# A change to a kernel

A Trainium2 kernel in raw Bass. Each change is traced through the code before it is run; then its result is given, and at the end why.

## The inputs

The reference program's inputs, by name, type and shape:

~~~text
x: float32 [32, 512, 56, 56]
L0_conv_fc_w: float32 [32, 512]
L0_conv_abn_g: float32 [32]
L0_conv_abn_b: float32 [32]
L0_conv_abn_m: float32 [32]
L0_conv_abn_v: float32 [32]
L0_conv_ch_w: float32 [512, 32]
L0_conv_ch_b: float32 [512]
L0_conv_fl_w: float32 [512, 32]
L0_conv_fl_b: float32 [512]
L0_conv_kn_w: float32 [4, 32]
L0_conv_kn_b: float32 [4]
L0_conv_weight: float32 [4, 512, 512]
L0_conv_bn_g: float32 [512]
L0_conv_bn_b: float32 [512]
L0_conv_bn_m: float32 [512]
L0_conv_bn_v: float32 [512]
~~~

## The kernel

This version passes the check below.

~~~python
import concourse.bass as bass
from concourse import mybir
from contextlib import ExitStack
P = 128
GROUP = 16
HIDDEN = 32
KERNELS = 4
CHUNKS = 7
RING = 2 * CHUNKS
BANKS = 7
X_SCALE = 256.0
W_TOP = 2.0 ** 15
GN_EPS = 1e-5
BN_EPS = 1e-5
def columns(ct):
    sizes = [("fc", ct * HIDDEN), ("heads", (2 * ct + KERNELS) * (HIDDEN + 1)),
             ("bn_v", ct), ("abn_v", HIDDEN), ("abn_g", HIDDEN), ("abn_b", HIDDEN), ("abn_m", HIDDEN),
             ("bn_g", ct), ("bn_b", ct), ("bn_m", ct), ("ident", P)]
    at, where = 0, {}
    for name, n in sizes:
        where[name] = (at, at + n)
        at += n
    return where, at
class Turn:
    def __init__(self, engine, i):
        self.engine, self.i, self.known = engine, i, {}
    def at(self, per_turn, c):
        if isinstance(self.i, int):
            return self.i * per_turn + c
        if per_turn not in self.known:
            self.known[per_turn] = self.engine.snap(self.i * per_turn)
        return self.known[per_turn] + c
def build(nc, x, wt, par, out):
    f32, f16 = mybir.dt.float32, mybir.dt.float16
    ALU, ACT, AX = mybir.AluOpType, mybir.ActivationFunctionType, mybir.AxisListType
    B, C, HW = x.shape
    CT = C // P
    COLS = HW // CHUNKS
    TURNS = B // 2
    HEADS = 2 * CT + KERNELS
    where, n_par = columns(CT)
    x_d = x.rearrange("b (t p) n -> b p t n", p=P)
    out_d = out.rearrange("b (t p) n -> b p t n", p=P)
    ctx = ExitStack()
    with ctx:
        def sb(name, shape, dt=f32):
            return ctx.enter_context(nc.sbuf_tensor(name, shape, dt))
        def sem(name):
            return ctx.enter_context(nc.semaphore(name))
        xs = sb("x_ring", [P, 2, CT, HW])
        xn = sb("x_norm", [P, 2, CT, COLS])
        xhi = sb("x_hi", [P, 2, CT, COLS], f16)
        xlo = sb("x_lo", [P, 2, CT, COLS], f16)
        y = sb("y", [P, 2, CT, COLS])
        w = sb("weight", [P, CT, KERNELS, CT, P])
        mix = sb("mixed_weight", [P, CT, CT, P])
        whi = sb("w_hi", [P, 2, CT, CT, P], f16)
        wlo = sb("w_lo", [P, 2, CT, CT, P], f16)
        pa = sb("params", [P, n_par])
        ones = sb("ones", [P, P])
        bst = sb("chunk_stats", [P, 2, CT, CHUNKS, 6])
        SQ = 32
        mv = sb("mean_var", [P, SQ // 2, 2])
        turned = sb("turned_mean_var", [P, SQ])
        group_sum = sb("group_sums", [P, 2, SQ // GROUP])
        back = sb("group_mean_rows", [P, 2, SQ // GROUP, GROUP])
        away = sb("turned_deviation", [P, SQ])
        spread = sb("turned_spread", [P, SQ])
        grouped = sb("group_mean_var", [P, 2, SQ // 2, 2])
        gm = sb("group_mean", [P, CT])
        dev = sb("mean_deviation", [P, CT])
        ve = sb("var_eps", [P, CT])
        ln = sb("ln_var", [P, CT])
        r0 = sb("rstd_guess", [P, CT])
        tmp = sb("newton", [P, CT])
        rstd = sb("rstd", [P, CT])
        nscale = sb("norm_scale", [P, 2, CT])
        nbias = sb("norm_bias", [P, 2, CT])
        pooled = sb("pooled", [P, CT])
        fcp = sb("fc_pooled", [P, CT, HIDDEN])
        fcs = sb("fc_sums", [P, HIDDEN])
        hid = sb("hidden", [P, HIDDEN + 1])
        prod = sb("head_products", [P, HEADS, HIDDEN + 1])
        fca = sb("fc_scaled", [P, CT, HIDDEN])
        hbias = sb("hidden_bias", [P, HIDDEN])
        z = sb("logits", [P, HEADS])
        kmax = sb("kernel_max", [P, 1])
        ez = sb("exp_logits", [P, HEADS])
        sig = sb("sigmoids", [P, 2 * CT])
        ksum = sb("kernel_sum", [P, 1])
        katt = sb("kernel_att", [P, KERNELS])
        catt = sb("channel_att_scaled", [P, CT])
        oscale = sb("out_scale", [P, 2, CT])
        V36 = CT + HIDDEN
        v_all = sb("bn_vars", [P, V36])
        ln_all = sb("bn_ln", [P, V36])
        r_all = sb("bn_guess", [P, V36])
        t_all = sb("bn_newton", [P, V36])
        rs_all = sb("bn_rstd", [P, V36])
        inv = sb("bn_scale", [P, CT])
        arow = sb("abn_scale", [P, HIDDEN])
        obias = sb("out_bias", [P, CT])
        wsum = sb("weight_abs_sums", [P, CT])
        wsum1 = sb("weight_abs_sum", [P, 1])
        wtop = sb("weight_top", [1, 1])
        wall = sb("weight_top_all", [P, 1])
        wscale = sb("weight_scale", [P, 1])
        acc = [ctx.enter_context(nc.psum_tensor(f"product_{k}", [P, 512], f32)) for k in range(BANKS)]
        small = ctx.enter_context(nc.psum_tensor("small", [P, 512], f32))
        hid_p = small[:, 256:256 + HIDDEN]
        top_row, top_all = small[0:1, 64:64 + P], small[:, 200:201]
        BLOCK_W = KERNELS * CT * P
        xn_free = xn[:, :, :, :].rearrange("p a t n -> p (a t n)")[:, 0:BLOCK_W]
        xhi0 = whi[:, 1].rearrange("p o t c -> p (o t c)")[:, 0:CT * COLS].rearrange("p (t n) -> p t n", t=CT)
        xlo0 = wlo[:, 1].rearrange("p o t c -> p (o t c)")[:, 0:CT * COLS].rearrange("p (t n) -> p t n", t=CT)
        xn0 = y[:, 1]
        awake = ones[:, :].bitcast(f16)
        def by_block(tile):
            return tile[:, :, :, :].rearrange("p o t c -> p o (t c)")
        def p_(name):
            return pa[:, where[name][0]:where[name][1]]
        def ring(slot):
            u, n = divmod(slot, CHUNKS)
            return xs[:, u, :, n * COLS:(n + 1) * COLS]
        params_in = sem("params_in")
        weight_in = [sem(f"weight_in_{o}") for o in range(CT)]
        piece_in = [sem(f"piece_in_{j}") for j in range(4 * CT)]
        tile_stats = sem("tile_stats")
        chunk_in = [sem(f"chunk_in_{k}") for k in range(RING)]
        chunk_out = [sem(f"chunk_out_{k}") for k in range(RING)]
        order = sem("vector_order")
        stats_done = sem("stats_done")
        wsum_ready = sem("wsum_ready")
        catt_ready = sem("catt_ready")
        oscale_ready = sem("oscale_ready")
        first_w_ready = sem("first_w_ready")
        wtop_ready = sem("wtop_ready")
        const_ready = sem("const_ready")
        means_ready = sem("means_ready")
        mv_clear = sem("mv_clear")
        var_ready = sem("var_ready")
        norm_ready = sem("norm_ready")
        pooled_ready = sem("pooled_ready")
        logits_ready = sem("logits_ready")
        att_ready = sem("att_ready")
        mix_ready = sem("mix_ready")
        first_mix_ready = sem("first_mix_ready")
        wlo_ready = sem("wlo_ready")
        lo_ready = sem("lo_ready")
        add_done = sem("add_done")
        ln_ready = sem("ln_ready")
        guess_ready = sem("guess_ready")
        exp_ready = sem("exp_ready")
        mix0_ready = sem("mix0_ready")
        whi_ready = sem("whi_ready")
        abs_done = sem("abs_done")
        first_whi_ready = sem("first_whi_ready")
        xn_ready = sem("xn_ready")
        hi_ready = sem("hi_ready")
        evac_done = sem("evac_done")
        bn_order = sem("bn_order")
        bn_vars_ready = sem("bn_vars_ready")
        bn_guess_ready = sem("bn_guess_ready")
        bn_ready = sem("bn_ready")
        fca_ready = sem("fca_ready")
        xn0_ready = sem("xn0_ready")
        first_hi_ready = sem("first_hi_ready")
        first_mix0_ready = sem("first_mix0_ready")
        residual_in = sem("residual_in")
        tail_biased = sem("tail_biased")
        tail_done = [sem(f"tail_done_{t}") for t in range(CT)]
        tail_out = [sem(f"tail_out_{t}") for t in range(CT)]
        mm_done = sem("mm_done")
        top_moved = sem("top_moved")
        hid_done = sem("hid_done")
        block = ctx.enter_context(nc.Block())
        NORM_AHEAD, SPLIT_AHEAD = 2, 1
        EARLY_ADDS = CHUNKS
        PIECES = [(0, 0, 1), (0, 1, 3), (0, 3, 5), (0, 5, 7), (1, 0, 2), (1, 2, 4), (1, 4, 6), (1, 6, 7),
                  (2, 0, 1), (2, 1, 3), (2, 3, 5), (2, 5, 7), (3, 0, 2), (3, 2, 4), (3, 4, 6), (3, 6, 7)]
        @block.sync
        def _(sp):
            def load(b, slot):
                n = slot % CHUNKS
                sp.dma_start(ring(slot), x_d[b, :, :, n * COLS:(n + 1) * COLS]).then_inc(chunk_in[slot], 16)
            for j, (t, n, end) in enumerate(PIECES):
                cols = slice(n * COLS, end * COLS)
                sp.dma_start(xs[:, 0, t, cols], x_d[0, :, t, cols]).then_inc(piece_in[j], 16)
            sp.dma_start(pa[:, :], par).then_inc(params_in, 16)
            for o in range(CT):
                sp.dma_start(w[:, o], wt[:, o]).then_inc(weight_in[o], 16)
            for slot in range(CHUNKS, RING):
                load(1, slot)
            def refill(s):
                if s < 2:
                    sp.wait_ge(first_hi_ready, CT * (s + 1))
                if s == 0:
                    sp.wait_ge(xn0_ready, CT)
                else:
                    sp.wait_ge(xn_ready, s + 1)
                load(2, s)
            def product_alone(s):
                sp.wait_ge(evac_done, BANKS + CT * (s + 1))
                sp.dma_start(out_d[0, :, :, s * COLS:(s + 1) * COLS], y[:, s % 2]).then_inc(chunk_out[s], 16)
            def first_half():
                refill(0)
                refill(1)
                refill(2)
                product_alone(0)
                product_alone(1)
                for s in range(3, CHUNKS):
                    refill(s)
                    product_alone(s - 1)
                product_alone(CHUNKS - 1)
            def body(i, last, first=False):
                turn = Turn(sp, i)
                if first:
                    first_half()
                for s in range(EARLY_ADDS if first else 0, RING - 1 if last else RING):
                    n = s % CHUNKS
                    b = 2 * i + s // CHUNKS
                    sp.wait_ge(add_done, turn.at(2 * RING, 4 + 2 * (s + 1)))
                    sp.dma_start(out_d[b, :, :, n * COLS:(n + 1) * COLS], ring(s)).then_inc(chunk_out[s], 16)
                    if not last:
                        sp.wait_ge(chunk_out[s], turn.at(16, 16))
                        load(b + 2, s)
            body(0, False, True)
            with sp.Fori(1, TURNS - 1) as i:
                body(i, False)
            body(TURNS - 1, True)
            for t in range(CT):
                sp.wait_ge(tail_done[t], 1)
                sp.dma_start(out_d[B - 1, :, t, (CHUNKS - 1) * COLS:], ring(RING - 1)[:, t]).then_inc(tail_out[t], 16)
            for s in range(RING):
                sp.wait_ge(chunk_out[s], 16 * (TURNS if s < RING - 1 else TURNS - 1))
            for t in range(CT):
                sp.wait_ge(tail_out[t], 16)
        @block.scalar
        def _(act):
            def norm(turn, f, t, fresh=False):
                u = f // CHUNKS % 2
                if t == 0:
                    act.wait_ge(norm_ready, turn.at(2, f // CHUNKS + 1))
                    if not fresh:
                        act.wait_ge(lo_ready, turn.at(RING, f - 1))
                ins = nc.scalar.activation(xn[:, f % 2, t], ring(f % RING)[:, t], ACT.Identity,
                                           bias=nbias[:, u, t:t + 1], scale=nscale[:, u, t:t + 1])
                if t == CT - 1:
                    ins.then_inc(xn_ready, 1)
            def split(turn, f):
                act.wait_ge(xn_ready, turn.at(RING, f + 1))
                nc.scalar.activation(xhi[:, f % 2], xn[:, f % 2], ACT.Copy).then_inc(hi_ready, 1)
            def evacuate(turn, s, t, first):
                k = 4 * s + t
                u = s // CHUNKS
                act.wait_ge(mm_done, turn.at(4 * RING, k + 1))
                if first and s < 2 + EARLY_ADDS:
                    if s >= 2 and t == 0:
                        act.wait_ge(chunk_out[s - 2], 16)
                elif t % 2 == 0:
                    act.wait_ge(add_done, turn.at(2 * RING, 2 * s + t // 2 + 1))
                nc.scalar.activation(y[:, s % 2, t], acc[k % BANKS][:, 0:COLS], ACT.Identity,
                                     bias=obias[:, t:t + 1], scale=oscale[:, u, t:t + 1]).then_inc(evac_done, 1)
            def guess(turn, b):
                act.wait_ge(var_ready, turn.at(2, b + 1))
                nc.scalar.activation(ln[:, :], ve[:, :], ACT.Ln).then_inc(ln_ready, 1)
                act.wait_ge(ln_ready, turn.at(2, b + 2))
                nc.scalar.activation(r0[:, :], ln[:, :], ACT.Exp, scale=-0.5).then_inc(guess_ready, 1)
            def exponentials(turn, b):
                act.wait_ge(logits_ready, turn.at(2, b + 1))
                nc.scalar.activation(ez[:, :], z[:, :], ACT.Exp, scale=-1.0).then_inc(exp_ready, 1)
            def first_mix(turn, b):
                act.wait_ge(att_ready, turn.at(2, b + 1))
                if b or not isinstance(turn.i, int):
                    act.wait_ge(wlo_ready, turn.at(2, b))
                nc.scalar.activation(by_block(mix), w[:, :, 0].rearrange("p o t c -> p o (t c)"), ACT.Copy,
                                     scale=katt[:, 0:1]).then_inc(mix0_ready, 1)
            def split_weight(turn, b):
                act.wait_ge(mix_ready, turn.at(2, b))
                for t in range(CT):
                    nc.scalar.activation(whi[:, b % 2, :, t], mix[:, :, t], ACT.Copy,
                                         scale=catt[:, t:t + 1]).then_inc(whi_ready, 1)
            def top(o):
                act.wait_ge(weight_in[o], 16)
                if o:
                    act.wait_ge(abs_done, o)
                nc.scalar.activation(xn_free, w[:, o].rearrange("p k t c -> p (k t c)"), ACT.Abs,
                                     accum_out=wsum[:, o:o + 1]).then_inc(abs_done, 1)
            def first_hi(s, t):
                if s == 0 and t == 0:
                    act.wait_ge(norm_ready, 1)
                nc.scalar.activation(xhi0[:, t] if s == 0 else xhi[:, 1, t], ring(s)[:, t], ACT.Identity,
                                     bias=nbias[:, 0, t:t + 1], scale=nscale[:, 0, t:t + 1]).then_inc(first_hi_ready, 1)
            def mix_first(o):
                if o == 1:
                    act.wait_ge(att_ready, 1)
                nc.scalar.activation(mix[:, o], w[:, o, 0], ACT.Copy,
                                     scale=katt[:, 0:1]).then_inc(first_mix0_ready, 1)
            def weight_hi(o):
                if o == 0:
                    act.wait_ge(catt_ready, 1)
                act.wait_ge(first_mix_ready, o + 1)
                for t in range(CT):
                    nc.scalar.activation(whi[:, 0, o, t], mix[:, o, t], ACT.Copy,
                                         scale=catt[:, t:t + 1]).then_inc(first_whi_ready, 1)
            act.preload_act_table_set("natural_log_exp_and_others")
            act.sem_inc(evac_done, BANKS)
            act.sem_inc(ln_ready, 1)
            act.sem_inc(guess_ready, 1)
            act.sem_inc(whi_ready, CT)
            act.sem_inc(mix0_ready, 1)
            act.sem_inc(xn_ready, 1)
            act.sem_inc(hi_ready, 2)
            start = Turn(act, 0)
            act.wait_ge(bn_vars_ready, 1)
            nc.scalar.activation(ln_all[:, :], v_all[:, :], ACT.Ln).then_inc(bn_guess_ready, 1)
            act.wait_ge(bn_guess_ready, 1)
            nc.scalar.activation(r_all[:, :], ln_all[:, :], ACT.Exp, scale=-0.5).then_inc(bn_guess_ready, 1)
            guess(start, 0)
            top(0)
            top(1)
            exponentials(start, 0)
            top(2)
            mix_first(1)
            first_hi(0, 0)
            top(3)
            mix_first(2)
            first_hi(0, 1)
            first_hi(0, 2)
            first_hi(0, 3)
            weight_hi(0)
            weight_hi(1)
            for t in range(CT):
                first_hi(1, t)
            mix_first(3)
            weight_hi(2)
            weight_hi(3)
            act.wait_ge(abs_done, CT)
            for t in range(CT):
                norm(start, 1, t, True)
            for t in range(CT):
                norm(start, 2, t, True)
            split(start, 2)
            act.wait_ge(oscale_ready, 1)
            def body(i, last, first=False):
                turn = Turn(act, i)
                early = {"guess": (3, 3), "exp": (4, 2), "mix": (4, 2), "split": (5, 3)}
                usual = {"guess": (3, 0), "exp": (4, 0), "mix": (4, 1), "split": (5, 2)}
                for s in range(RING):
                    n, b = s % CHUNKS, s // CHUNKS + 1
                    prepare = not (last and b == 2)
                    at = early if first and b == 1 else usual
                    for t in range(CT):
                        if t == 0 and not (first and s < 2) and not (last and s + SPLIT_AHEAD >= RING):
                            split(turn, s + SPLIT_AHEAD)
                        if not (last and s == RING - 1):
                            evacuate(turn, s, t, first)
                        if last and s == RING - 2:
                            nc.scalar.activation(ring(s + 1)[:, t], ring(s + 1)[:, t], ACT.Identity,
                                                 bias=obias[:, t:t + 1]).then_inc(tail_biased, 1)
                        if not (first and s == 0) and not (last and s + NORM_AHEAD >= RING):
                            norm(turn, s + NORM_AHEAD, t)
                        if prepare:
                            if (n, t) == at["guess"]:
                                guess(turn, b)
                            if (n, t) == at["exp"]:
                                exponentials(turn, b)
                            if (n, t) == at["mix"]:
                                first_mix(turn, b)
                            if (n, t) == at["split"]:
                                split_weight(turn, b)
            body(0, False, True)
            with act.Fori(1, TURNS - 1) as i:
                body(i, False)
            body(TURNS - 1, True)
        @block.vector
        def _(dve):
            done = [0]
            def step(ins):
                done[0] += 1
                ins.then_inc(order, 1)
            def after(turn, younger=0):
                dve.wait_ge(order, turn.at(2 * STEPS, done[0] - younger))
            STEPS = 28 + CT
            def stats(turn, f, t):
                if t == 0:
                    loads_before = f // RING + (1 if f % RING >= CHUNKS else 0)
                    dve.wait_ge(chunk_in[f % RING], turn.at(16, 16 * loads_before))
                ins = nc.vector.bn_stats(bst[:, f // CHUNKS % 2, t, f % CHUNKS], ring(f % RING)[:, t])
                if t == CT - 1:
                    ins.then_inc(stats_done, 1)
            def piece_stats(j):
                t, n, end = PIECES[j]
                dve.wait_ge(piece_in[j], 16)
                for n in range(n, end):
                    ins = nc.vector.bn_stats(bst[:, 0, t, n], ring(n)[:, t])
                    if t == CT - 1:
                        ins.then_inc(stats_done, 1)
                    elif n == CHUNKS - 1:
                        ins.then_inc(tile_stats, 1)
                if end < CHUNKS:
                    return
                if t == CT - 1:
                    stats_complete(start, 0)
                else:
                    dve.wait_ge(tile_stats, t + 1)
                    if t == 0:
                        dve.wait_ge(mv_clear, 2)
                ins = nc.vector.bn_aggr(mv[:, t], bst[:, 0, t].rearrange("p c k -> p (c k)"))
                if t == CT - 1:
                    ins.then_inc(means_ready, 1)
            def split(turn, f):
                dve.wait_ge(hi_ready, turn.at(RING, f + 1))
                nc.vector.tensor_tensor(xlo[:, f % 2], xn[:, f % 2], xhi[:, f % 2], ALU.subtract).then_inc(lo_ready, 1)
            def add(turn, s, half):
                dve.wait_ge(evac_done, turn.at(4 * RING, BANKS + 4 * s + 2 * half + 2))
                two = slice(2 * half, 2 * half + 2)
                nc.vector.tensor_tensor(ring(s)[:, two], ring(s)[:, two], y[:, s % 2, two], ALU.add).then_inc(add_done, 1)
            def newton(turn, r, guess_, v, t):
                step(nc.vector.tensor_tensor(t, guess_, guess_, ALU.mult))
                after(turn)
                step(nc.vector.tensor_tensor(t, t, v, ALU.mult))
                after(turn)
                step(nc.vector.tensor_scalar(t, t, -0.5, 1.5, ALU.mult, ALU.add))
                after(turn)
                step(nc.vector.tensor_tensor(r, guess_, t, ALU.mult))
                after(turn)
            def stats_complete(turn, b):
                dve.wait_ge(stats_done, turn.at(RING, CHUNKS * (b + 1)))
            def channel_means(turn, b):
                for t in range(CT):
                    ins = nc.vector.bn_aggr(mv[:, t], bst[:, b % 2, t].rearrange("p c k -> p (c k)"))
                ins.then_inc(means_ready, 1)
            def halves(tile):
                return tile.rearrange("p (g c) -> p g c", c=GROUP)
            def group_mean(turn, b):
                dve.wait_ge(means_ready, turn.at(2, b + 1))
                step(nc.vector.transpose(turned[:, :], mv[:, :, :].rearrange("p t k -> p (t k)")))
                after(turn)
                step(nc.vector.reduce_sum(group_sum[:, 0], halves(turned[:, :]), AX.X))
                after(turn)
                step(nc.vector.tensor_scalar(back[:, 0], group_sum[:, 0].unsqueeze(2).to_broadcast([P, SQ // GROUP, GROUP]),
                                             1.0 / GROUP, None, ALU.mult))
                after(turn)
            def group_var(turn, b):
                step(nc.vector.tensor_tensor(away[:, :], turned[:, :], back[:, 0].rearrange("p g c -> p (g c)"), ALU.subtract))
                after(turn)
                step(nc.vector.tensor_tensor(spread[:, :], away[:, :], away[:, :], ALU.mult))
                after(turn)
                step(nc.vector.reduce_sum(group_sum[:, 1], halves(spread[:, :]), AX.X))
                after(turn)
                step(nc.vector.tensor_scalar(back[:, 1], group_sum[:, 1].unsqueeze(2).to_broadcast([P, SQ // GROUP, GROUP]),
                                             1.0 / GROUP, None, ALU.mult))
                after(turn)
                step(nc.vector.transpose(grouped[:, :, :, :].rearrange("p j t k -> p (j t k)"),
                                         back[:, :, :, :].rearrange("p j g c -> p (j g c)")))
                after(turn)
                nc.vector.scalar_tensor_tensor(out=ve[:, :], in0=grouped[:, 0, 0:CT, 1], scalar=GN_EPS,
                                               in1=grouped[:, 1, 0:CT, 0], op0=ALU.add,
                                               op1=ALU.add).then_inc(var_ready, 1)
                step(nc.vector.tensor_tensor(dev[:, :], mv[:, 0:CT, 0], grouped[:, 0, 0:CT, 0], ALU.subtract))
                step(nc.vector.tensor_copy(gm[:, :], grouped[:, 0, 0:CT, 0]))
            def norms(turn, b):
                u = b % 2
                dve.wait_ge(guess_ready, turn.at(2, b + 2))
                newton(turn, rstd[:, :], r0[:, :], ve[:, :], tmp[:, :])
                step(nc.vector.tensor_tensor(pooled[:, :], dev[:, :], rstd[:, :], ALU.mult))
                step(nc.vector.tensor_scalar(nscale[:, u], rstd[:, :], X_SCALE, None, ALU.mult))
                after(turn, 1)
                step(nc.vector.tensor_tensor(fcp[:, :, :], fca[:, :, :],
                                             pooled[:, :].unsqueeze(2).to_broadcast([P, CT, HIDDEN]), ALU.mult))
                after(turn)
                nc.vector.tensor_reduce(fcs[:, :], fcp[:, :, :].rearrange("p t a -> p a t"), AX.X,
                                        ALU.add).then_inc(pooled_ready, 1)
                nc.vector.scalar_tensor_tensor(out=nbias[:, u], in0=gm[:, :], scalar=-1.0, in1=nscale[:, u],
                                               op0=ALU.mult, op1=ALU.mult).then_inc(norm_ready, 1)
            def logits(turn, b):
                dve.wait_ge(hid_done, turn.at(2, b + 1))
                step(nc.vector.tensor_tensor(hid[:, 0:HIDDEN], hid_p, hbias[:, :], ALU.add))
                after(turn)
                step(nc.vector.scalar_tensor_tensor(out=prod[:, :, :],
                                                    in0=hid[:, :].unsqueeze(1).to_broadcast([P, HEADS, HIDDEN + 1]),
                                                    scalar=0.0, in1=p_("heads").rearrange("p (j a) -> p j a", a=HIDDEN + 1),
                                                    op0=ALU.max, op1=ALU.mult))
                after(turn)
                step(nc.vector.tensor_reduce(z[:, :], prod[:, :, :], AX.X, ALU.add))
                after(turn)
                step(nc.vector.reduce_max(kmax[:, :], z[:, 2 * CT:HEADS], AX.X))
                after(turn)
                nc.vector.tensor_scalar(z[:, 2 * CT:HEADS], z[:, 2 * CT:HEADS], kmax[:, 0:1], -1.0,
                                        ALU.subtract, ALU.mult).then_inc(logits_ready, 1)
            def attentions(turn, b):
                dve.wait_ge(exp_ready, turn.at(2, b + 1))
                step(nc.vector.reduce_sum(ksum[:, :], ez[:, 2 * CT:HEADS], AX.X))
                step(nc.vector.tensor_scalar(sig[:, :], ez[:, 0:2 * CT], 1.0, None, ALU.add))
                after(turn, 1)
                step(nc.vector.reciprocal(ksum[:, :], ksum[:, :]))
                after(turn, 1)
                step(nc.vector.reciprocal(sig[:, :], sig[:, :]))
                after(turn, 1)
                nc.vector.tensor_scalar(katt[:, :], ez[:, 2 * CT:HEADS], ksum[:, 0:1], None,
                                        ALU.mult).then_inc(att_ready, 1)
            def scaled_attentions(turn, b):
                after(turn)
                step(nc.vector.tensor_tensor(oscale[:, b % 2], sig[:, CT:2 * CT], inv[:, :], ALU.mult))
                return nc.vector.tensor_scalar(catt[:, :], sig[:, 0:CT], wscale[:, 0:1], None, ALU.mult)
            def mix_kernel(turn, b, k):
                if k == 1:
                    dve.wait_ge(att_ready, turn.at(2, b + 1))
                    dve.wait_ge(mix0_ready, turn.at(2, b + 1))
                else:
                    after(turn)
                ins = nc.vector.scalar_tensor_tensor(out=by_block(mix), in0=w[:, :, k].rearrange("p o t c -> p o (t c)"),
                                                     scalar=katt[:, k:k + 1], in1=by_block(mix),
                                                     op0=ALU.mult, op1=ALU.add)
                if k == KERNELS - 1:
                    ins.then_inc(mix_ready, 1)
                else:
                    step(ins)
            def split_weight(turn, b, t):
                if t == 0:
                    dve.wait_ge(mix_ready, turn.at(2, b))
                dve.wait_ge(whi_ready, turn.at(2 * CT, CT * b + t + 1))
                ins = nc.vector.scalar_tensor_tensor(out=wlo[:, b % 2, :, t], in0=mix[:, :, t], scalar=catt[:, t:t + 1],
                                                     in1=whi[:, b % 2, :, t], op0=ALU.mult, op1=ALU.subtract)
                if t == CT - 1:
                    ins.then_inc(wlo_ready, 1)
                else:
                    step(ins)
            start = Turn(dve, 0)
            dve.sem_inc(add_done, 4 + 2 * EARLY_ADDS)
            nc.vector.memset(mv[:, :, :], 0.0).then_inc(mv_clear, 1)
            nc.vector.memset(hid[:, HIDDEN:HIDDEN + 1], 1.0).then_inc(mv_clear, 1)
            nc.vector.memset(ones[:, :], 1.0).then_inc(const_ready, 1)
            for j in range(len(PIECES)):
                piece_stats(j)
            group_mean(start, 0)
            group_var(start, 0)
            dve.wait_ge(fca_ready, 1)
            norms(start, 0)
            def add_kernel(o, k):
                if k == 1 and o:
                    dve.wait_ge(first_mix0_ready, o)
                else:
                    after(start)
                if k == 1:
                    dve.wait_ge(weight_in[o], 16)
                ins = nc.vector.scalar_tensor_tensor(out=mix[:, o], in0=w[:, o, k], scalar=katt[:, k:k + 1],
                                                     in1=mix[:, o], op0=ALU.mult, op1=ALU.add)
                if k == KERNELS - 1:
                    ins.then_inc(first_mix_ready, 1)
                else:
                    step(ins)
            def first_split(o):
                dve.wait_ge(first_mix_ready, o + 1)
                for t in range(CT):
                    dve.wait_ge(first_whi_ready, CT * o + t + 1)
                    nc.vector.scalar_tensor_tensor(out=wlo[:, 0, o, t], in0=mix[:, o, t], scalar=catt[:, t:t + 1],
                                                   in1=whi[:, 0, o, t],
                                                   op0=ALU.mult, op1=ALU.subtract).then_inc(first_w_ready, 1)
            def first_norm(t):
                if t == 0:
                    dve.wait_ge(norm_ready, 1)
                nc.vector.tensor_scalar(xn0[:, t], ring(0)[:, t], nscale[:, 0, t:t + 1], nbias[:, 0, t:t + 1],
                                        ALU.mult, ALU.add).then_inc(xn0_ready, 1)
            dve.wait_ge(bn_ready, 1)
            first_norm(0)
            logits(start, 0)
            attentions(start, 0)
            dve.wait_ge(att_ready, 1)
            dve.wait_ge(weight_in[0], 16)
            step(nc.vector.tensor_scalar(mix[:, 0], w[:, 0, 0], katt[:, 0:1], None, ALU.mult))
            add_kernel(0, 1)
            add_kernel(0, 2)
            add_kernel(0, 3)
            add_kernel(1, 1)
            add_kernel(1, 2)
            dve.wait_ge(abs_done, CT)
            nc.vector.reduce_sum(wsum1[:, :], wsum[:, :], AX.X).then_inc(wsum_ready, 1)
            add_kernel(1, 3)
            dve.wait_ge(top_moved, 1)
            nc.vector.reduce_max(wtop[:, :], top_row, AX.X).then_inc(wtop_ready, 1)
            first_norm(1)
            dve.wait_ge(top_moved, 2)
            step(nc.vector.tensor_scalar(wall[:, :], top_all, 1e-30, None, ALU.max))
            after(start)
            step(nc.vector.reciprocal(wscale[:, :], wall[:, :]))
            after(start)
            nc.vector.tensor_scalar(catt[:, :], sig[:, 0:CT], wscale[:, 0:1], W_TOP, ALU.mult,
                                    ALU.mult).then_inc(catt_ready, 1)
            step(nc.vector.tensor_scalar(wscale[:, :], wscale[:, :], W_TOP, None, ALU.mult))
            add_kernel(2, 1)
            dve.wait_ge(catt_ready, 1)
            first_split(0)
            add_kernel(2, 2)
            first_split(1)
            add_kernel(2, 3)
            add_kernel(3, 1)
            add_kernel(3, 2)
            add_kernel(3, 3)
            first_norm(2)
            first_norm(3)
            first_split(2)
            dve.wait_ge(xn0_ready, CT)
            dve.wait_ge(first_hi_ready, CT)
            nc.vector.tensor_tensor(xlo0, xn0, xhi0, ALU.subtract).then_inc(lo_ready, 1)
            first_split(3)
            step(nc.vector.tensor_scalar(inv[:, :], inv[:, :], wall[:, 0:1], 1.0 / (W_TOP * X_SCALE), ALU.mult, ALU.mult))
            after(start)
            nc.vector.tensor_tensor(oscale[:, 0], sig[:, CT:2 * CT], inv[:, :], ALU.mult).then_inc(oscale_ready, 1)
            dve.wait_ge(first_hi_ready, 2 * CT)
            dve.wait_ge(xn_ready, 2)
            nc.vector.tensor_tensor(xlo[:, 1], xn[:, 1], xhi[:, 1], ALU.subtract).then_inc(lo_ready, 1)
            dve.sem_inc(wlo_ready, 1)
            split(start, 2)
            before = done[0]
            def stats_at(s, t):
                u, n = divmod(s, CHUNKS)
                near, far = CHUNKS * (u + 1), CHUNKS * (u + 2)
                whole = {(0, 0): near + 3, (0, 2): near + 4, (1, 0): near + 5, (1, 3): near + 6,
                         (2, 2): far, (4, 0): far + 1, (6, 2): far + 2}
                return [(whole[n, t], tile) for tile in range(CT)] if (n, t) in whole else []
            def first_stats_at(s, t):
                whole = {(0, 0): 7, (0, 1): 8, (0, 2): 9, (0, 3): 10, (2, 2): 11, (2, 3): 12, (3, 0): 13,
                         (3, 2): 14, (5, 0): 15, (6, 2): 16}
                return [(whole[s, t], tile) for tile in range(CT)] if (s, t) in whole else []
            def body(i, last, first=False):
                turn = Turn(dve, i)
                done[0] = before
                early = {"means": (3, 1), "mean": (3, 1), "var": (3, 1), "norms": (4, 0), "logits": (4, 2),
                         "att": (4, 3), "mix": [(5, 0), (5, 1), (5, 2)], "split": {(6, 0): (0, 1, 2, 3)}}
                usual = {"means": (2, 0), "mean": (2, 1), "var": (3, 0), "norms": (3, 1), "logits": (3, 3),
                         "att": (4, 1), "mix": [(4, 2), (5, 0), (5, 1)], "split": {(5, 3): (0, 1), (6, 0): (2, 3)}}
                for s in range(RING):
                    n, b = s % CHUNKS, s // CHUNKS + 1
                    prepare = not (last and b == 2)
                    at = early if first and b == 1 else usual
                    for t in range(CT):
                        if (n, t) == (2, 0) and prepare and at is usual:
                            stats_complete(turn, b)
                        if t == 0 and s and not (first and s - 1 < EARLY_ADDS):
                            add(turn, s - 1, 1)
                        for f, tile in (first_stats_at if first and s < CHUNKS else stats_at)(s, t):
                            if not (last and f >= RING):
                                stats(turn, f, tile)
                        if prepare and (n, t) == at["norms"]:
                            norms(turn, b)
                        if prepare and (n, t) == at["att"]:
                            attentions(turn, b)
                            step(scaled_attentions(turn, b))
                        if t == 1 and not (first and s < 2) and not (last and s + SPLIT_AHEAD >= RING):
                            split(turn, s + SPLIT_AHEAD)
                        if t == 2 and not (first and s < EARLY_ADDS) and not (last and s == RING - 1):
                            add(turn, s, 0)
                        if prepare:
                            if (n, t) == at["means"]:
                                if at is early:
                                    stats_complete(turn, b)
                                channel_means(turn, b)
                            if (n, t) == at["mean"]:
                                group_mean(turn, b)
                            if (n, t) == at["var"]:
                                group_var(turn, b)
                            if (n, t) == at["logits"]:
                                logits(turn, b)
                            if (n, t) in at["mix"]:
                                mix_kernel(turn, b, 1 + at["mix"].index((n, t)))
                            if (n, t) in at["split"]:
                                for j in at["split"][n, t]:
                                    split_weight(turn, b, j)
                    if s == CHUNKS - 1:
                        assert done[0] - before == STEPS, done[0] - before
                if not last:
                    add(turn, RING - 1, 1)
                    return
                for t in range(CT):
                    k = CT * (RING - 1) + t
                    dve.wait_ge(tail_biased, t + 1)
                    dve.wait_ge(mm_done, turn.at(4 * RING, k + 1))
                    nc.vector.scalar_tensor_tensor(out=ring(RING - 1)[:, t], in0=acc[k % BANKS][:, 0:COLS],
                                                   scalar=oscale[:, 1, t:t + 1], in1=ring(RING - 1)[:, t],
                                                   op0=ALU.mult, op1=ALU.add).then_inc(tail_done[t], 1)
            body(0, False, True)
            with nc.Fori(1, TURNS - 1, engines=[mybir.EngineType.DVE], head_slot={mybir.EngineType.DVE: 0}) as i:
                body(i, False)
            body(TURNS - 1, True)
        @block.gpsimd
        def _(pool):
            done = [0]
            def step(ins):
                done[0] += 1
                ins.then_inc(bn_order, 1)
            def after():
                pool.wait_ge(bn_order, done[0])
            pool.wait_ge(params_in, 16)
            nc.gpsimd.tensor_scalar(v_all[:, :], pa[:, where["bn_v"][0]:where["abn_v"][1]], BN_EPS, None,
                                    ALU.add).then_inc(bn_vars_ready, 1)
            pool.wait_ge(bn_guess_ready, 2)
            step(nc.gpsimd.tensor_tensor(t_all[:, :], r_all[:, :], r_all[:, :], ALU.mult))
            after()
            step(nc.gpsimd.tensor_tensor(t_all[:, :], t_all[:, :], v_all[:, :], ALU.mult))
            after()
            step(nc.gpsimd.tensor_scalar(t_all[:, :], t_all[:, :], -0.5, 1.5, ALU.mult, ALU.add))
            after()
            step(nc.gpsimd.tensor_tensor(rs_all[:, :], r_all[:, :], t_all[:, :], ALU.mult))
            after()
            step(nc.gpsimd.tensor_tensor(arow[:, :], p_("abn_g"), rs_all[:, CT:V36], ALU.mult))
            step(nc.gpsimd.tensor_tensor(inv[:, :], p_("bn_g"), rs_all[:, 0:CT], ALU.mult))
            after()
            nc.gpsimd.tensor_tensor(fca[:, :, :], p_("fc").rearrange("p (t a) -> p t a", t=CT),
                                    arow[:, :].unsqueeze(1).to_broadcast([P, CT, HIDDEN]), ALU.mult).then_inc(fca_ready, 1)
            step(nc.gpsimd.tensor_tensor(hbias[:, :], p_("abn_m"), arow[:, :], ALU.mult))
            step(nc.gpsimd.tensor_tensor(obias[:, :], p_("bn_m"), inv[:, :], ALU.mult))
            after()
            step(nc.gpsimd.tensor_tensor(hbias[:, :], p_("abn_b"), hbias[:, :], ALU.subtract))
            after()
            nc.gpsimd.tensor_tensor(obias[:, :], p_("bn_b"), obias[:, :], ALU.subtract).then_inc(bn_ready, 1)
            def residual(s):
                cols = slice(s * COLS, (s + 1) * COLS)
                pool.wait_ge(chunk_out[s], 16)
                pool.dma_start(out_d[0, :, :, cols], x_d[0, :, :, cols], accum_op=ALU.add).then_inc(residual_in, 16)
            for s in range(EARLY_ADDS):
                residual(s)
            pool.wait_ge(residual_in, 16 * EARLY_ADDS)
        @block.tensor
        def _(pe):
            def hidden(turn, b):
                pe.wait_ge(pooled_ready, turn.at(2, b + 1))
                nc.tensor.matmul(hid_p, ones[:, :], fcs[:, :], start=True, stop=True).then_inc(hid_done, 1)
            start = Turn(pe, 0)
            pe.wait_ge(params_in, 16)
            pe.wait_ge(const_ready, 1)
            hidden(start, 0)
            def keep_awake(n):
                for _ in range(n):
                    nc.tensor.matmul(acc[BANKS - 1][:, 0:2 * P], awake[:, 0:P], awake[:, :], start=True, stop=True)
            keep_awake(40)
            pe.wait_ge(wsum_ready, 1)
            nc.tensor.matmul(top_row, wsum1[:, 0:1], p_("ident"), start=True, stop=True).then_inc(top_moved, 1)
            keep_awake(5)
            pe.wait_ge(wtop_ready, 1)
            nc.tensor.matmul(top_all, ones[0:1, :], wtop[0:1, 0:1], start=True, stop=True).then_inc(top_moved, 1)
            keep_awake(9)
            def product(turn, s, o):
                k = 4 * s + o
                u = s // CHUNKS
                if o == 0:
                    if s % CHUNKS == 0:
                        pe.wait_ge(wlo_ready, turn.at(2, u + 1))
                    pe.wait_ge(lo_ready, turn.at(RING, s + 1))
                pe.wait_ge(evac_done, turn.at(4 * RING, k + 1))
                bank = acc[k % BANKS][:, 0:COLS]
                for t in range(CT):
                    hi, lo = xhi[:, s % 2, t], xlo[:, s % 2, t]
                    nc.tensor.matmul(bank, whi[:, u, o, t], hi, start=(t == 0), stop=False)
                    nc.tensor.matmul(bank, whi[:, u, o, t], lo, start=False, stop=False)
                    ins = nc.tensor.matmul(bank, wlo[:, u, o, t], hi, start=False, stop=(t == CT - 1))
                ins.then_inc(mm_done, 1)
            def first_bank(s, o):
                return acc[(CT * s + o) % BANKS][:, 0:COLS]
            def first_high(s, o, t):
                if t == 0:
                    pe.wait_ge(evac_done, CT * s + o + 1)
                hi = xhi0[:, t] if s == 0 else xhi[:, 1, t]
                pe.wait_ge(first_hi_ready, CT * s + t + 1)
                pe.wait_ge(first_whi_ready, CT * o + t + 1)
                nc.tensor.matmul(first_bank(s, o), whi[:, 0, o, t], hi, start=(t == 0), stop=False)
            def first_weight_low(s, o, t):
                hi = xhi0[:, t] if s == 0 else xhi[:, 1, t]
                pe.wait_ge(first_w_ready, CT * o + t + 1)
                nc.tensor.matmul(first_bank(s, o), wlo[:, 0, o, t], hi, start=False, stop=False)
            def first_low(s, o):
                lo = xlo0 if s == 0 else xlo[:, 1]
                pe.wait_ge(lo_ready, s + 1)
                for t in range(CT):
                    ins = nc.tensor.matmul(first_bank(s, o), whi[:, 0, o, t], lo[:, t], start=False, stop=(t == CT - 1))
                ins.then_inc(mm_done, 1)
            def first_products():
                for o in (0, 1):
                    for t in range(CT):
                        first_high(0, o, t)
                    for t in range(CT):
                        first_weight_low(0, o, t)
                for t in range(CT):
                    for o in (0, 1):
                        first_high(1, o, t)
                        first_weight_low(1, o, t)
                for s in (0, 1):
                    for t in range(CT):
                        first_high(s, 2, t)
                for s in (0, 1):
                    for t in range(CT):
                        first_weight_low(s, 2, t)
                for t in range(CT):
                    first_high(0, 3, t)
                first_low(0, 0)
                for t in range(CT):
                    first_weight_low(0, 3, t)
                for o in range(1, CT):
                    first_low(0, o)
                for o in range(CT - 1):
                    first_low(1, o)
                for t in range(CT):
                    first_high(1, CT - 1, t)
                    first_weight_low(1, CT - 1, t)
                first_low(1, CT - 1)
            def body(i, last, first=False):
                turn = Turn(pe, i)
                if first:
                    first_products()
                for s in range(2 if first else 0, RING):
                    n, b = s % CHUNKS, s // CHUNKS + 1
                    prepare = not (last and b == 2)
                    for o in range(CT):
                        product(turn, s, o)
                        if prepare and (n, o) == ((4, 1) if first and b == 1 else (3, 2)):
                            hidden(turn, b)
            body(0, False, True)
            with pe.Fori(1, TURNS - 1) as i:
                body(i, False)
            body(TURNS - 1, True)
def kernel(x, L0_conv_fc_w, L0_conv_abn_g, L0_conv_abn_b, L0_conv_abn_m, L0_conv_abn_v, L0_conv_ch_w, L0_conv_ch_b,
           L0_conv_fl_w, L0_conv_fl_b, L0_conv_kn_w, L0_conv_kn_b, L0_conv_weight, L0_conv_bn_g, L0_conv_bn_b,
           L0_conv_bn_m, L0_conv_bn_v):
    import numpy as np
    import concourse.bacc as bacc
    from concourse.bass_utils import run_bass_kernel_spmd
    x = np.asarray(x)
    B, C, H, W = x.shape
    CT = C // P
    where, n_par = columns(CT)
    f = np.float32
    par = np.zeros((P, n_par), f)
    def put(name, a):
        a = np.asarray(a)
        lo, hi = where[name]
        par[:, lo:hi] = a.reshape(-1, hi - lo)
    def by_channel(a):
        a = np.asarray(a)
        return np.swapaxes(a.reshape(CT, P, *a.shape[1:]), 0, 1)
    def everywhere(a):
        a = np.asarray(a)
        return np.broadcast_to(a, (P, *a.shape))
    put("fc", by_channel(np.asarray(L0_conv_fc_w).T))
    heads = np.concatenate([by_channel(L0_conv_ch_w), by_channel(L0_conv_fl_w), everywhere(L0_conv_kn_w)], 1)
    biases = np.concatenate([by_channel(L0_conv_ch_b), by_channel(L0_conv_fl_b), everywhere(L0_conv_kn_b)], 1)
    put("heads", np.concatenate([heads, biases[:, :, None]], 2))
    for name, a in (("g", L0_conv_abn_g), ("b", L0_conv_abn_b), ("m", L0_conv_abn_m), ("v", L0_conv_abn_v)):
        put("abn_" + name, everywhere(a))
    for name, a in (("g", L0_conv_bn_g), ("b", L0_conv_bn_b), ("m", L0_conv_bn_m), ("v", L0_conv_bn_v)):
        put("bn_" + name, by_channel(a))
    put("ident", np.eye(P, dtype=f))
    wt = np.asarray(L0_conv_weight).reshape(KERNELS, CT, P, CT, P)
    wt = np.ascontiguousarray(wt.transpose(4, 1, 0, 3, 2))
    nc = bacc.Bacc("TRN2", target_bir_lowering=False, num_devices=1)
    arrays = {"x": np.ascontiguousarray(x.reshape(B, C, H * W)), "wt": wt, "par": par}
    args = [nc.dram_tensor(n, a.shape, mybir.dt.from_np(a.dtype), kind="ExternalInput").ap() for n, a in arrays.items()]
    out = nc.dram_tensor("out", (B, C, H * W), mybir.dt.float32, kind="ExternalOutput").ap()
    build(nc, *args, out)
    r = run_bass_kernel_spmd(nc, [arrays], core_ids=[0])
    return r.results[0]["out"].reshape(B, C, H, W)
~~~

## The check

Each version is built for the chip and then run in the instruction-level simulator with its race detector on. The run must end, and the outputs must be finite and agree with the reference within bounds. A version can fail by a data race, a semaphore race, a deadlock, NaN or inf, wrong values, a read of memory that it has not written, or a refusal by the build. The simulator fills memory that was never written with NaN and refuses most reads of bytes that still belong to an earlier tile. The race detector takes semaphore waits and drains, with what follows from them, as order. Queue order serves between TensorE's matmuls and transposes, except in the row-tile case below; on another engine it does not order a compute instruction's write after an earlier compute instruction's read, whatever the distance. It also counts as data races, when nothing orders them, two engines on one PSUM bank and 32-partition quadrant, reads included; two matmuls from different row tiles of one tiling mode into one bank and quadrant; and two Pool instructions in which different Q7 cores both read or both write the same 16 partitions, the cores being counted from each operand's start partition. A wait on an engine's compute instruction covers its earlier compute instructions. Most reads of SBUF or PSUM bytes last written under another tensor's name are refused, padding included.

## Change 1, to the kernel above

~~~diff
--- before.py
+++ after.py
@@ -156,6 +156,7 @@
         abs_done = sem("abs_done")
         first_whi_ready = sem("first_whi_ready")
         xn_ready = sem("xn_ready")
+        first_xn_ready = sem("first_xn_ready")
         hi_ready = sem("hi_ready")
         evac_done = sem("evac_done")
         bn_order = sem("bn_order")
@@ -196,6 +197,8 @@
                     sp.wait_ge(first_hi_ready, CT * (s + 1))
                 if s == 0:
                     sp.wait_ge(xn0_ready, CT)
+                elif s == 1:
+                    sp.wait_ge(first_xn_ready, 1)
                 else:
                     sp.wait_ge(xn_ready, s + 1)
                 load(2, s)
@@ -309,7 +312,7 @@
             act.sem_inc(guess_ready, 1)
             act.sem_inc(whi_ready, CT)
             act.sem_inc(mix0_ready, 1)
-            act.sem_inc(xn_ready, 1)
+            act.sem_inc(xn_ready, 2)
             act.sem_inc(hi_ready, 2)
             start = Turn(act, 0)
             act.wait_ge(bn_vars_ready, 1)
@@ -335,9 +338,6 @@
             mix_first(3)
             weight_hi(2)
             weight_hi(3)
-            act.wait_ge(abs_done, CT)
-            for t in range(CT):
-                norm(start, 1, t, True)
             for t in range(CT):
                 norm(start, 2, t, True)
             split(start, 2)
@@ -609,7 +609,7 @@
             after(start)
             nc.vector.tensor_tensor(oscale[:, 0], sig[:, CT:2 * CT], inv[:, :], ALU.mult).then_inc(oscale_ready, 1)
             dve.wait_ge(first_hi_ready, 2 * CT)
-            dve.wait_ge(xn_ready, 2)
+            dve.wait_ge(first_xn_ready, 1)
             nc.vector.tensor_tensor(xlo[:, 1], xn[:, 1], xhi[:, 1], ALU.subtract).then_inc(lo_ready, 1)
             dve.sem_inc(wlo_ready, 1)
             split(start, 2)
@@ -715,6 +715,13 @@
             step(nc.gpsimd.tensor_tensor(hbias[:, :], p_("abn_b"), hbias[:, :], ALU.subtract))
             after()
             nc.gpsimd.tensor_tensor(obias[:, :], p_("bn_b"), obias[:, :], ALU.subtract).then_inc(bn_ready, 1)
+            pool.wait_ge(norm_ready, 1)
+            pool.wait_ge(abs_done, CT)
+            pool.wait_ge(catt_ready, 1)
+            for t in range(CT):
+                ins = nc.gpsimd.tensor_scalar(xn[:, 1, t], ring(1)[:, t], nscale[:, 0, t:t + 1], nbias[:, 0, t:t + 1],
+                                              ALU.mult, ALU.add)
+            ins.then_inc(first_xn_ready, 1)
             def residual(s):
                 cols = slice(s * COLS, (s + 1) * COLS)
                 pool.wait_ge(chunk_out[s], 16)
~~~

### Trace

1. Hunks, in order.
- A semaphore `first_xn_ready` is declared.
- In the sync engine's `refill`, slot 1 waits for `first_xn_ready` 1 where it waited for `xn_ready` 2.
- The scalar engine's opening `sem_inc(xn_ready, …)` goes from 1 to 2.
- `act.wait_ge(abs_done, CT)` and the four `norm(start, 1, t, True)` go away.
- VectorE waits for `first_xn_ready` 1 in place of `xn_ready` 2 before computing `xlo[:, 1]`.
- GpSimd gains three waits and four `tensor_scalar` from `ring(1)[:, t]` into `xn[:, 1, t]`; the last one increments `first_xn_ready`.

2. Count of `xn_ready`. Before: 1 + norm 1 + norm 2 = 3 by the scalar engine's `split(start, 2)`, which waits for f+1 = 3. After: 2 + norm 2 = 3. In body 0, s=0 runs no norm; s=1 runs norm 3, giving 4, and `split(turn, 3)` at s=2 waits for 4. A middle turn i begins with 14i+2 counts from slots 0 and 1 of its own turn, as before. `refill(2)` waits for 3, which needs norm 2's increment since the opening gives only 2; `refill(3)` needs 4. In the last turn no norm runs for s+2 ≥ 14. All increments come from the scalar engine in one sequence and the totals match. No consumer is shifted.

3. Overlap of scratch. PIECES names tiles 0 to 3, so CT = 4. `BLOCK_W` = 4·4·128 = 2048 floats, and `xn_free` is the head of `xn`. One half of `xn` is 4·COLS floats. With COLS at most 512 (one bank), the `top` writes cover half 0 and, if COLS is below 512, the start of half 1. So both new-order writers of `xn` must follow all four `Abs` instructions. GpSimd has `pool.wait_ge(abs_done, CT)`, and `abs_done` reaches 4 only with all four finished. That covers half 1.

4. Does norm 2 on the scalar engine, writing `xn[:, 0]`, still follow `top(3)` now that its `abs_done` wait is removed? With `fresh=True` it waits only for `norm_ready` 1, which does not imply it. The queue alone is not to be relied on. But `weight_hi(0)` comes earlier in the same stream with `act.wait_ge(catt_ready, 1)`. The producer of `catt_ready` on VectorE is issued after `dve.wait_ge(abs_done, CT)` and after `top_moved` 2, which itself depends on `wsum_ready`, raised by the `reduce_sum` behind that `abs_done` wait. So `catt_ready` 1 implies `abs_done` 4, and norm 2 is ordered. The removed wait was implied already.

5. The inputs of the GpSimd instructions. `ring(1)` for batch 0 arrives by the `piece_in` DMAs; VectorE waits on all 16 before `norms(start, 0)`, whose last instruction increments `norm_ready`. That same instruction writes `nbias[:, 0]`, and `nscale[:, 0]` was written earlier on VectorE, with an `after` wait later in the stream. GpSimd waits `norm_ready` 1. All bytes read are written and ordered.

6. Later overwrites of what GpSimd reads.
- `ring(1)` is refilled by `load(2, 1)`: `refill(1)` waits `first_hi_ready` 8 for the scalar reads and `first_xn_ready` 1 for GpSimd's. The increment sits on tile 3's instruction, and a wait on it covers tiles 0 to 2. The statistics reads precede `norm_ready`, hence both.
- `nscale[:, 0]` and `nbias[:, 0]` are rewritten by `norms(turn, 2)` in turn 0, after VectorE itself waited `first_xn_ready`.
Both closed.

7. Readers and overwriters of `xn[:, 1]`. The `xlo[:, 1]` subtract waits `first_hi_ready` 8 and `first_xn_ready` 1, so it sees all four tiles. The next writer is the scalar engine's norm 3 at s=1, t=0: `lo_ready` at f-1 = 2. `lo_ready` 2 needs the subtract of slot 1, which followed GpSimd's writes. Write after write and write after read are both held. The following `split(start, 2)` on VectorE waits `hi_ready` 3, from the scalar split that waited `xn_ready` 3, so `xn[:, 0]` does not depend on the removed wait.

8. Can it hang? GpSimd now waits for `catt_ready` before the `residual` loop. VectorE needs `fca_ready` and `bn_ready` to get there; both are incremented earlier in GpSimd's stream. The chain to `catt_ready` goes through the scalar engine's `top`, the exponentials and TensorE's two top matmuls; none waits for `first_xn_ready` or for a residual DMA. `refill(1)` may delay SP, but SP's weight and second-image loads are issued before `first_half`. Evacuations s=0 and s=1 do not wait on `chunk_out`; s=2 waits `chunk_out[0]`, issued after `refill(2)`, which needs only norm 2. No cycle appears.

9. Semaphore order. `first_xn_ready` has one increment and two waiters at 1. `catt_ready` is incremented once: later turns use `step(scaled_attentions(...))`, which increments `order`. `abs_done` stops at 4. The second `norm_ready` increment comes after VectorE's wait on `first_xn_ready`, so after GpSimd's wait.

10. Legality. The operands are float32 in SBUF, with no PSUM, which GpSimd could not touch by the Trainium skill's PSUM page. The two pointer scalars share a dtype. Every operand starts at partition 0, so each Q7 core stays on its own 16 partitions; the four writes are disjoint and none reads another's output. The form is the one `first_norm` uses on VectorE. The Trainium skill does not say that GpSimd refuses pointer scalars.

11. Values. x·scale + bias is now rounded as multiply then add, while `xhi` comes from the scalar engine's affine. `xlo` = `xn` − `xhi` still recovers `xn`, to the float16 rounding of `xlo`; slot 0 is already done this way.

12. Weighing. No fault was met. The riskiest access is norm 2's write of `xn[:, 0]` over the `Abs` scratch without its own wait; `act.wait_ge(catt_ready, 1)` in `weight_hi(0)` closes it. The new GpSimd write is closed by `pool.wait_ge(abs_done, CT)`. The forecast is a pass, with a small remainder for GpSimd's operand form.

Verdict before the run: it passes the check (chance of passing: 91 in 100).

### Result

The version passed the check. It also gave the right result on a Trainium2 chip.

## Why change 1 passed

A near version failed with a semaphore race:

~~~text
SemaphoreRace: SP (I-85) waits for semaphore $177 xn_ready >= 2, which can be met by Pool (I-2753) (incremented it to 2) and also by Activation (I-476) (incremented it to 3): on hardware the wait may pass after either.
~~~

From that version to this one:

~~~diff
--- before.py
+++ after.py
@@ -157,4 +157,5 @@
         first_whi_ready = sem("first_whi_ready")
         xn_ready = sem("xn_ready")
+        first_xn_ready = sem("first_xn_ready")
         hi_ready = sem("hi_ready")
         evac_done = sem("evac_done")
@@ -197,4 +198,6 @@
                 if s == 0:
                     sp.wait_ge(xn0_ready, CT)
+                elif s == 1:
+                    sp.wait_ge(first_xn_ready, 1)
                 else:
                     sp.wait_ge(xn_ready, s + 1)
@@ -310,5 +313,5 @@
             act.sem_inc(whi_ready, CT)
             act.sem_inc(mix0_ready, 1)
-            act.sem_inc(xn_ready, 1)
+            act.sem_inc(xn_ready, 2)
             act.sem_inc(hi_ready, 2)
             start = Turn(act, 0)
@@ -607,5 +610,5 @@
             nc.vector.tensor_tensor(oscale[:, 0], sig[:, CT:2 * CT], inv[:, :], ALU.mult).then_inc(oscale_ready, 1)
             dve.wait_ge(first_hi_ready, 2 * CT)
-            dve.wait_ge(xn_ready, 2)
+            dve.wait_ge(first_xn_ready, 1)
             nc.vector.tensor_tensor(xlo[:, 1], xn[:, 1], xhi[:, 1], ALU.subtract).then_inc(lo_ready, 1)
             dve.sem_inc(wlo_ready, 1)
@@ -719,5 +722,5 @@
                 ins = nc.gpsimd.tensor_scalar(xn[:, 1, t], ring(1)[:, t], nscale[:, 0, t:t + 1], nbias[:, 0, t:t + 1],
                                               ALU.mult, ALU.add)
-            ins.then_inc(xn_ready, 1)
+            ins.then_inc(first_xn_ready, 1)
             def residual(s):
                 cols = slice(s * COLS, (s + 1) * COLS)
~~~

The change moves slot 1's normalisation from the scalar engine to GpSimd, while norm 2 stays on the scalar engine. The easiest thing to break was the meaning of an `xn_ready` count.

In the near version GpSimd's last instruction ended with `ins.then_inc(xn_ready, 1)` and the opening increment was 1. Two engines then raised the same semaphore with nothing ordering them. The message names the pair: SP's wait for `xn_ready >= 2` can be met by Pool (I-2753) or by Activation (I-476). That wait is `refill(1)`. Had the scalar engine come first, `load(2, 1)` could overwrite `ring(1)` while GpSimd still read it. VectorE's `dve.wait_ge(xn_ready, 2)` was likely exposed in the same way. No run shows either consequence.

Here `ins.then_inc(first_xn_ready, 1)` gives GpSimd its own semaphore, and both consumers of slot 1 wait for it. `act.sem_inc(xn_ready, 2)` replaces the lost count, so every `xn_ready` increment is the scalar engine's and norm 2 still brings 3. The deciding rule, that a wait must not be open to an increment it does not count and that is ordered neither after the wait nor after the increments it counts, comes from the check and the message.

The `Abs` scratch is also safe: GpSimd waits `abs_done` 4, and norm 2 follows `weight_hi(0)`'s `catt_ready` wait, which implies it.

The trace in hindsight. The forecast was right. Steps 2 and 9 decided it: "All increments come from the scalar engine in one sequence", and `first_xn_ready` has one increment and two waiters. Those two facts are what the near version lacked. Recounted: 2 + 1 = 3 before `split(start, 2)`; turn 0 adds 13, giving 16 = 14·1 + 2 at the start of turn 1. Step 4's chain through `catt_ready` holds too.



Step 10 took up pointer scalars on GpSimd. The build and the simulator run settle that this form is accepted here, and the chip run gave the right result with it. Step 11's rounding difference stayed within the bounds.

To carry over. When one of several producers behind a counted semaphore moves to another engine, check whether an increment that a wait does not count can now stand in for one that it counts; if so, order the uncounted increment after that wait or after the increments the wait counts, or give the moved producer its own semaphore, and then the old count must be made up. For each wait removed, find the wait in the same stream, ahead of the access it guarded, that still implies it.
